# A change to a kernel

A Trainium2 kernel in raw Bass for eight cores. Each change is traced through the code before it is run; then its result is given, and at the end why.

## The inputs

From the reference program:

~~~python
kernel_name = 'mk_seq_preln_d1_jaxref_1024_75665b'
def setup_inputs(seed: int = 0):
    np.random.seed(seed)
    _w = jnp.asarray
    def _L0_attn_setup():
        import jax, jax.numpy as jnp
        import numpy as np
        HEADS = 16
        NUM_CHUNKS = 8
        key = jax.random.key(seed)
        ks = jax.random.split(key, 6)
        B, T, C = (4, 4096, 1024)
        s = 1.0 / np.sqrt(C)
        x = jax.random.normal(ks[0], (B, T, C), jnp.float32)
        Wqkv = jax.random.normal(ks[1], (3 * C, C), jnp.float32) * s
        Wout = jax.random.normal(ks[2], (C, C), jnp.float32) * s
        bout = jnp.zeros((C,), jnp.float32)
        Wl1 = jax.random.normal(ks[3], (64, 1), jnp.float32)
        bl1 = jnp.zeros((64,), jnp.float32)
        Wl2 = jax.random.normal(ks[4], (HEADS, 64), jnp.float32) * 0.125
        bl2 = jnp.zeros((HEADS,), jnp.float32)
        return dict(x=x, Wqkv=Wqkv, Wout=Wout, bout=bout, Wl1=Wl1, bl1=bl1, Wl2=Wl2, bl2=bl2)
    _L0_attn_in = _L0_attn_setup()
    def _L0_ffn_setup():
        import jax, jax.numpy as jnp
        import numpy as np
        HIDDEN_SIZE = 1024
        NUM_EXPERTS = 8
        MOE_INTERMEDIATE_SIZE = 1408
        NUM_EXPERTS_PER_TOK = 2
        SHARED_EXPERT_INTERMEDIATE_SIZE = 2816
        B, T = (2, 1024)
        W_SCALE = 0.02
        key = jax.random.key(seed)
        ks = jax.random.split(key, 8)
        H, E, I, SI = (HIDDEN_SIZE, NUM_EXPERTS, MOE_INTERMEDIATE_SIZE, SHARED_EXPERT_INTERMEDIATE_SIZE)
        return {'x': jax.random.normal(ks[0], (B, T, H), jnp.float32), 'gate_w': jax.random.normal(ks[1], (E, H), jnp.float32) * W_SCALE, 'experts_gate_up': jax.random.normal(ks[2], (E, 2 * I, H), jnp.float32) * W_SCALE, 'experts_down': jax.random.normal(ks[3], (E, H, I), jnp.float32) * W_SCALE, 'shared_gate_w': jax.random.normal(ks[4], (SI, H), jnp.float32) * W_SCALE, 'shared_up_w': jax.random.normal(ks[5], (SI, H), jnp.float32) * W_SCALE, 'shared_down_w': jax.random.normal(ks[6], (H, SI), jnp.float32) * W_SCALE, 'shared_expert_gate_w': jax.random.normal(ks[7], (1, H), jnp.float32) * W_SCALE}
    _L0_ffn_in = _L0_ffn_setup()
    _d = {
        "L0_attn_x": _L0_attn_in["x"],
        "L0_attn_Wqkv": _L0_attn_in["Wqkv"],
        "L0_attn_Wout": _L0_attn_in["Wout"],
        "L0_attn_bout": _L0_attn_in["bout"],
        "L0_attn_Wl1": _L0_attn_in["Wl1"],
        "L0_attn_bl1": _L0_attn_in["bl1"],
        "L0_attn_Wl2": _L0_attn_in["Wl2"],
        "L0_attn_bl2": _L0_attn_in["bl2"],
        "L0_ffn_gate_w": _L0_ffn_in["gate_w"],
        "L0_ffn_experts_gate_up": _L0_ffn_in["experts_gate_up"],
        "L0_ffn_experts_down": _L0_ffn_in["experts_down"],
        "L0_ffn_shared_gate_w": _L0_ffn_in["shared_gate_w"],
        "L0_ffn_shared_up_w": _L0_ffn_in["shared_up_w"],
        "L0_ffn_shared_down_w": _L0_ffn_in["shared_down_w"],
        "L0_ffn_shared_expert_gate_w": _L0_ffn_in["shared_expert_gate_w"],
    }
    _x0 = _d["L0_attn_x"]
    _d["L0_attn_x"] = jax.random.normal(jax.random.fold_in(jax.random.key(seed), 1), (8, 2048, 1024), dtype=_x0.dtype)
    del _x0
    return _d
~~~

## The kernel

This version passes the check below. Parts that the changes do not touch are left out, as marked.

~~~python
import contextlib
import numpy as np
import concourse.bass as bass
import concourse.mybir as mybir
from concourse.bass_utils import run_bass_kernel_spmd
F32 = mybir.dt.float32
BF16 = mybir.dt.bfloat16
I32 = mybir.dt.int32
U32 = mybir.dt.uint32
AF = mybir.ActivationFunctionType
ALU = mybir.AluOpType
AX = mybir.AxisListType
T = 2048
C = 1024
KC = 8
NT = 16
NP = 8
NG = 32
E = 8
I_MOE = 1408
# ... lines 21 to 27 stand in the diff
ROW = sum(NPIECE)
NW = 768
OOB = 4095
CORDER = (1, 6, 2, 5, 3, 4)
B_HI = 0
B_XL = 0
B_XN = 6144
B_WQK = 8192
B_V = 24576
B_LO = 33792
B_WOUT = B_LO
# ... lines 39 to 46 left out
B_WV = B_XNT2 + 8192
# ... lines 48 to 55 left out
K_BI = 23
K_LE = 62
# ... lines 58 to 64 stand in the diff
    d_wqk = nc.dram_tensor("wqk", [128, 16384], F32, kind="ExternalInput")
    d_wv = nc.dram_tensor("wv", [128, 8192], F32, kind="ExternalInput")
    d_wout = nc.dram_tensor("wout", [128, 8192], F32, kind="ExternalInput")
    d_ffnw = [nc.dram_tensor(f"ffnw{q}", [NW, NPIECE[q]], F32, kind="ExternalInput")
              for q in range(3)]
    d_edw = nc.dram_tensor("edw", [256, ROW], F32, kind="ExternalInput")
    d_shw = nc.dram_tensor("shw", [256, ROW], F32, kind="ExternalInput")
    d_gw = nc.dram_tensor("gw", [128, KC * NE], F32, kind="ExternalInput")
    d_bout = nc.dram_tensor("boutp", [128, C], F32, kind="ExternalInput")
    d_idn = nc.dram_tensor("idn", [128, 128], F32, kind="ExternalInput")
    d_onesf = nc.dram_tensor("onesf", [128, 128], F32, kind="ExternalInput")
    d_ups = nc.dram_tensor("ups", [128, 128], F32, kind="ExternalInput")
    d_wl1t = nc.dram_tensor("wl1t", [1, 64], F32, kind="ExternalInput")
# ... lines 78 to 90 stand in the diff
    IDB = nc.alloc_sbuf_tensor("idb", [128, 128], BF16)
    UPS = nc.alloc_sbuf_tensor("upss", [128, 128], BF16)
    GW = nc.alloc_sbuf_tensor("gwsb", [128, KC * NE], F32)
    LGA = nc.alloc_sbuf_tensor("lga", [128, NT * NE], F32)
# ... lines 95 to 104 left out
    PB = [nc.alloc_psum_tensor(f"pb{i}", [128, 512], F32) for i in range(8)]
    def bfv(off, n, p=128):
        return BIG[0:p, off:off + n]
    def f32v(off, nf, p=128):
        return BIG[0:p, off:off + 2 * nf].bitcast(F32)
    WQK = bfv(B_WQK, 16384)
    WV = bfv(B_WV, 8192)
    WOUT = bfv(B_WOUT, 8192)
# ... lines 113 to 128 left out
    WS = bfv(0, B_XNT2)
    HI = B_HI
    LO = B_LO
    LOGP = f32v(B_XN2, 2048, 1)
    H1 = f32v(B_XN2 + 4096, 2048, 65)
    def sc(off, n, p=128):
        return BIG[0:p, B_SCR + off:B_SCR + off + n]
    def scf(off, nf, p=128):
        return BIG[0:p, B_SCR + off:B_SCR + off + 2 * nf].bitcast(F32)
# ... lines 138 to 140 left out
    f0 = 13312
    CST = scf(f0, N_CST)
# ... lines 143 to 148 left out
    TE = scf(f0, NBLK * 8)
# ... lines 150 to 154 left out
    MX1, MX2, TM, SGT, RC16, SM16, PO1, PO2 = V16
# ... lines 156 to 159 left out
    NEX, NB, CB, ST8 = V8
    EB = scf(f0, NBLK + 1)
    f0 += 80
    DE = scf(f0, NBLK + 1)
    f0 += 80
    WUP = sc(f0, 80).bitcast(U32)
    f0 += 80
    WDN = sc(f0, 80).bitcast(U32)
# ... lines 168 to 183 stand in the diff
    b1, b2, b3 = [B_XNT2 + i * 4096 for i in (1, 2, 3)]
    XG = [bfv(b1, 1024), bfv(b1 + 1024, 1024)] + [sc(i * 1024, 1024) for i in range(4)]
    XTB = [bfv(b1 + 2048, 1024), bfv(b1 + 3072, 1024)]
# ... lines 187 to 192 stand in the diff
        return ap.rearrange("p (t e) -> p t e", e=e)
    LG3 = v3(LGA[:], NE)
    KDE = CST[:, K_DE:K_DE + 8]
    K128 = CST[:, K_K128:K_K128 + 15]
    KBI = CST[:, K_BI:K_BI + NBLK]
    KLE = v3(CST[:, K_LE:K_LE + 64])
# ... lines 199 to 206 stand in the diff
    assert len(ORDER) == NBLK
    def slot(b):
        return ORDER[b][0]
    def nth(b):
        return ORDER[b][1]
    def blk(b):
        return nth(b) if slot(b) == 0 else NBLK - 1 - nth(b)
    def after(b):
        rest = [j for j in range(b + 1, NBLK) if slot(j) == slot(b)]
        return rest[0] if rest else None
# ... lines 217 to 222 stand in the diff
        return tg * 22 + i
    def sh_base(i):
        return (HI, i) if i < 11 else (LO, i - 11)
    SLICES = [(k, q, c0, c1) for k in range(6) for q, c0, c1 in (
# ... lines 227 to 246 left out
    QC = ((0, 4), (4, 4), (8, 3))
# ... lines 248 to 250 left out
    SCHED = [("ls", 0), ("ls", 1), ("ln", 0), ("lx", 0), ("ls", 2), ("ln", 1), ("lx", 1),
             ("ls", 3), ("ln", 2), ("lx", 2), ("ln", 3), ("lx", 3), ("lam", 0)]
# ... lines 253 to 303 left out
    for kind, lo, hi in (("lx", 0, NT), ("ln", 0, NT), ("ls", 0, NT)):
# ... lines 305 to 309 left out
    for tg in range(4):
        for i in range(22):
# ... lines 312 to 314 left out
            if i == 1 and tg:
                SCHED.append(("sd", tg - 1))
            if tg == 0:
                SCHED += late.get(i, [])
            for at, item in (((0, 8), "soft"), ((0, 12), "top2"), ((1, 4), "ranks"),
# ... lines 320 to 325 stand in the diff
    assert [it[1:] for it in SCHED if it[0] == "fx"] == [
        (t_, hf) for t_ in range(NT) for hf in (0, 1)]
    a_uses, t7_uses = [], []
    for it in SCHED:
        k_ = it[0]
# ... lines 331 to 348 left out
    def o_bank(it):
        return PB[a_of[it] % 2] if it[1] < 12 else PB[4 + it[2]]
    def s_bank(u, hp):
        return PB[3 + (2 * u + hp) % 3]
# ... lines 353 to 366 stand in the diff
        S = {nm: stack.enter_context(nc.semaphore(nm)) for nm in names}
        block = stack.enter_context(nc.Block())
        @block.sync
        def _(eng):
            def load_xl(t):
                if t >= 7:
                    eng.wait_ge(S["ln1"], t - 2)
                eng.dma_start(XL[(t - 4) % 3], d_x[t * 128:(t + 1) * 128, :]
                              ).then_inc(S["sXL%d" % ((t - 4) % 3)], 16)
# ... lines 376 to 383 left out
            def store_x2(t):
                eng.wait_ge(S["x2"], 2 * t + 2)
                eng.dma_start(d_out[t * 128:(t + 1) * 128, :], XR[t % 4]
# ... lines 387 to 389 left out
                              ).then_inc(S["sX%d" % t], 16)
# ... lines 391 to 409 stand in the diff
                elif it[0] == "l2n" and it[1] + 4 < NT:
                    load_xr(it[1] + 4)
            eng.wait_ge(S["sg"], 1)
            eng.wait_ge(S["att"], NG)
# ... lines 414 to 423 stand in the diff
            eng.dma_start(WQK[:, 0:2048], d_wqk[:, 0:2048]).then_inc(S["sQK0"], 16)
            eng.dma_start(WQK[:, 2048:4096], d_wqk[:, 2048:4096]).then_inc(S["sQK1"], 16)
# ... lines 426 to 435 stand in the diff
                k, q, c0, c1 = SLICES[i]
# ... lines 437 to 446 stand in the diff
                eng.wait_ge(S["ke" if which else "qe"], g + 1)
# ... lines 448 to 450 left out
                eng.tensor_tensor(SQ[i % 4], x, x, ALU.mult).then_inc(S["sq"], 1)
            def bound(g):
                eng.wait_ge(S["bm"], 2 * g + 2)
                if g >= 2:
                    eng.wait_ge(S["negb"], g - 1)
# ... lines 456 to 465 stand in the diff
                eng.tensor_tensor(XR[t % 4], XR[t % 4], BOUT, ALU.add
                                  ).then_inc(S["xrb"], 1)
            conv = 0
            for it in SCHED:
# ... lines 470 to 475 left out
                elif it[0] == "step":
                    g = it[1]
                    if 7 <= g < 11:
# ... lines 479 to 501 stand in the diff
                    t = it[1]
# ... lines 503 to 515 left out
                elif it[0] == "sc":
                    tg, i = it[1:]
# ... lines 518 to 564 stand in the diff
                o = (LO if slot(b) else HI) + (0, P1, P2)[q]
                eng.indirect_dma_start(
                    WS[:, o:o + NPIECE[q]], None, d_wb[q][:],
                    bass.IndirectOffsetOnAxis(ap=col, axis=0),
                    bounds_check=last_row, oob_is_err=False
                ).then_inc(S["sW%s%d" % ("abc"[q], slot(b))], 16)
            def scatter(b):
                eng.wait_ge(S["rye"], 2 * b + 2)
                if b:
                    eng.wait_ge(S["sSA"], 16 * b)
# ... lines 575 to 598 stand in the diff
                eng.wait_ge(S["ru"], 3 * b + 1)
# ... lines 600 to 607 left out
                if b:
                    eng.wait_ge(S["rd"], 2 * b)
# ... lines 610 to 615 stand in the diff
            scatter(NBLK - 1)
            eng.wait_ge(S["sSA"], 16 * NBLK)
        @block.tensor
        def _(eng):
            def mm(out, lhsT, rhs, start, stop):
                return eng.matmul(out, lhsT, rhs, start=start, stop=stop,
                                  skip_group_check=True)
# ... lines 623 to 632 left out
            def lam(part):
                if part == 1:
                    eng.wait_ge(S["sLM"], 48)
# ... lines 636 to 646 left out
            def q_or_k(which, g):
                s_, p = g // 8, g % 8
                b = bank_a(("qk"[which], g))
# ... lines 650 to 656 stand in the diff
                           XNT[s_ % 2][:, kc * 512:(kc + 1) * 512], kc == 0, kc == KC - 1)
                m.then_inc(S["kmm" if which else "qmm"], 1)
            def bound(which, g):
# ... lines 660 to 663 left out
                if i == 0:
                    eng.wait_ge(S["sW"], 16)
                mm(PB[2][:], ONESF[:], SQ[i % 4], True, True).then_inc(S["bmm"], 1)
# ... lines 667 to 709 left out
            def v_unit(s_, j):
# ... lines 711 to 717 stand in the diff
                    m = mm(b[:], XNT[s_ % 2][:, x0:x0 + 128], WV[:, o:o + 512],
                           kc == 0, kc == KC - 1)
                m.then_inc(S["vmm"], 1)
            def out_proj(t_, hf):
# ... lines 722 to 724 left out
                else:
                    b = o_bank(("o", t_, hf))
                    if t_ == 12:
                        eng.wait_ge(S["exp"], 4 * NG)
# ... lines 729 to 735 stand in the diff
                           WOUT[:, o:o + 512], kc == 0, kc == KC - 1)
                m.then_inc(S["omm"], 1)
            def s_chunk(tg, i):
                c = i_c(tg, i)
                base, j = sh_base(i)
# ... lines 741 to 747 stand in the diff
                    eng.wait_ge(S["qe"], NG)
# ... lines 749 to 754 left out
                m.then_inc(S["sg"], 1)
# ... lines 756 to 760 left out
                for kc in range(KC):
                    o = base + gu_off(j, kc, 1)
                    m = mm(PB[2 + c % 2][:], WS[:, o:o + 128],
                           XNT2[tg][:, kc * 512:(kc + 1) * 512], kc == 0, kc == KC - 1)
# ... lines 765 to 777 stand in the diff
                    t, hf = j // 2, j % 2
                    if i >= 4:
                        eng.wait_ge(S["sde"], i - 3)
# ... lines 781 to 787 left out
            def ranks():
                eng.wait_ge(S["rsel"], 1)
                eng.wait_ge(S["sde"], 8)
                eng.wait_ge(S["sUP"], 16)
                mm(PB[4][:, 0:128], UPS[:], SELT, True, False)
                for s_ in range(1, 16):
                    n = (16 - s_) * 8
                    mm(PB[4][:, s_ * 8:128], ONESF[:], SELT[:, 0:n], False, s_ == 15)
                for t in range(16):
# ... lines 797 to 806 stand in the diff
                    t_ = it[1]
                    o = bank_7(it)[:].bitcast(BF16)
                    if t_ == 0:
                        eng.wait_ge(S["sID"], 16)
# ... lines 811 to 831 left out
                elif k_ == "fx":
# ... lines 833 to 837 left out
                    for i in range(4):
                        c0 = (hf * 4 + i) * 128
# ... lines 840 to 856 left out
            def t_bank(use):
                i = t_of[use]
                if i >= 2:
                    nm, val = t_done(t_uses[i - 2])
                    eng.wait_ge(S[nm], val)
                else:
                    eng.wait_ge(S["sde"], 32)
# ... lines 864 to 871 left out
            def h_t(b, q):
                o = t_bank(("h", b, q))
                eng.wait_ge(S["rh"], 3 * b + q + 1)
                c0, nq = QC[q]
# ... lines 876 to 879 left out
            def gate_up(b, q):
                k = 3 * b + q
                w = QC[q][1] * 128
                base = LO if slot(b) else HI
# ... lines 884 to 890 stand in the diff
                    eng.wait_ge(S["rh"], k - 1)
# ... lines 892 to 895 left out
                for up, bank_ in ((0, gb), (1, ub)):
                    for kc in range(KC):
                        o = base + gu_off(4 * q, kc, up)
                        m = mm(bank_[:, 0:w], xt[:, kc * 128:(kc + 1) * 128],
                               WS[:, o:o + w], kc == 0, kc == KC - 1)
# ... lines 901 to 907 stand in the diff
                        eng.wait_ge(S["rye"], 2 * b - 1 + hf)
                    else:
                        eng.wait_ge(S["sde"], 32)
# ... lines 911 to 931 left out
        def _(eng):
# ... lines 933 to 942 left out
            def lam_a(part):
# ... lines 944 to 946 left out
                elif part == 1:
                    eng.wait_ge(S["sLM"], 48)
# ... lines 949 to 952 left out
                else:
                    eng.wait_ge(S["l2"], 1)
                    act(LCOL[:], PB[3][:, 0:256], AF.Exp, scale=-1.0).then_inc(S["lexp"], 1)
            for it in SCHED:
# ... lines 957 to 1022 left out
                elif k_ == "soft":
                    eng.wait_ge(S["ge"], NT)
                    eng.wait_ge(S["rd1"], 1)
                    act(SGT, LG3[:, :, 8], AF.Exp, scale=-1.0).then_inc(S["rsg"], 1)
                    act(EX, T1, AF.Exp).then_inc(S["rex"], 1)
                elif k_ == "sc":
                    c = i_c(*it[1:])
                    eng.wait_ge(S["sg"], c + 1)
                    if c >= 2:
                        eng.wait_ge(S["sh"], c - 1)
                    act(SGB[c % 2], PB[c % 2][:], AF.Silu).then_inc(S["ssil"], 1)
# ... lines 1034 to 1056 left out
        def _(eng):
            def tt_(out, a, b, op):
                return eng.tensor_tensor(out, a, b, op)
            def ts1(out, a, s, op):
                return eng.tensor_single_scalar(out, a, s, op)
            def red(out, a, op):
                return eng.tensor_reduce(out, a, AX.X, op)
            def over_t(a):
                return a.unsqueeze(1).broadcast_to((128, 16, 8))
# ... lines 1066 to 1079 left out
            SC3, T13, OH13, OH23, POS3, EX3 = [
                v3(a) for a in (SC, T1, OH1, OH2, POS, EX)]
            def top2():
                eng.wait_ge(S["rsg"], 1)
# ... lines 1084 to 1086 left out
                eng.wait_ge(S["rex"], 1)
# ... lines 1088 to 1115 left out
                tt_(SELT, OH1, OH2, ALU.add).then_inc(S["rsel"], 1)
            def places():
                eng.wait_ge(S["rrk"], 1)
# ... lines 1119 to 1135 left out
                tt_(CB, CB, ST8, ALU.subtract)
                eng.drain()
                tt_(CB, CB, KG39, ALU.add)
# ... lines 1139 to 1162 stand in the diff
                eng.drain()
                red(EB[:, 0:n], v3(TE), ALU.add)
                eng.drain()
                ts1(EB[:, 0:n], EB[:, 0:n], 7.0, ALU.min)
# ... lines 1167 to 1176 left out
                eng.drain().then_inc(S["rtab"], 1)
            def s_sum(i):
# ... lines 1179 to 1182 left out
                ts1(xa_of(t)[:, hf * 512:(hf + 1) * 512], PB[4 + i % 4][:],
                    SGT[:, t:t + 1], ALU.mult).then_inc(S["sde"], 1)
            for it in SCHED:
                k_ = it[0]
                if k_ == "lam":
                    if it[1] == 0:
                        eng.wait_ge(S["iota"], 1)
                        ts1(LOGP, LOGP, 1.0, ALU.add).then_inc(S["ip1"], 1)
# ... lines 1191 to 1220 left out
                elif k_ == "k":
# ... lines 1222 to 1226 left out
                    eng.tensor_copy(KR[g % 3], PB[a_of[it] % 2][:]).then_inc(S["ke"], 1)
# ... lines 1228 to 1237 left out
                elif k_ == "av":
# ... lines 1239 to 1247 left out
                    tt_(ATN[g % 2][:, c * 256:(c + 1) * 256].rearrange(
                            "p (a d) -> p a d", d=64),
                        ps[:, :, 0:64], RC[:].unsqueeze(2).broadcast_to((128, 4, 64)),
                        ALU.mult).then_inc(S["atn"], 1)
# ... lines 1252 to 1269 left out
                elif k_ == "o":
# ... lines 1271 to 1274 left out
                    tt_(x, o_bank(it)[:], x, ALU.add).then_inc(S["x2"], 1)
# ... lines 1276 to 1281 left out
                elif k_ == "soft":
                    eng.wait_ge(S["ge"], NT)
                    eng.wait_ge(S["sCN"], 32)
                    red(MX1, LG3[:, :, 0:8], ALU.max)
                    eng.drain()
                    tt_(T13, LG3[:, :, 0:8], over_e(MX1), ALU.subtract).then_inc(S["rd1"], 1)
                elif k_ == "top2":
# ... lines 1289 to 1294 stand in the diff
                    c = i_c(*it[1:])
# ... lines 1296 to 1304 left out
            def h_evict(b, q):
                c0, nq = QC[q]
# ... lines 1307 to 1312 left out
            def h_mul(b, q):
                k = 3 * b + q
                c0, nq = QC[q]
# ... lines 1316 to 1318 left out
                    eng.wait_ge(S["ht"], k - 2)
# ... lines 1320 to 1326 stand in the diff
                        eng.wait_ge(S["sSA"], 16 * (b - 3))
# ... lines 1328 to 1335 stand in the diff
                    h_evict(b - 1, 2)
# ... lines 1337 to 1354 left out
def prep_in_maps(inputs):
# ... lines 1356 to 1369 left out
    for hf in (0, 1):
        cols = slice(hf * I_MOE, (hf + 1) * I_MOE)
# ... lines 1372 to 1374 left out
    for e in range(E + 2):
# ... lines 1376 to 1378 left out
        rowsw[e * 128:(e + 1) * 128] = np.concatenate(parts + [_chunked_fm(dnt[e])], axis=1)
    cst = np.zeros((128, N_CST), np.float32)
    cst[:, K_DE:K_DE + 8] = 8 - np.arange(8)
    cst[:, K_K128:K_K128 + 15] = 128 * np.arange(1, 16)
# ... lines 1383 to 1395 stand in the diff
        ffnw1=np.ascontiguousarray(rowsw[128:896, P1:P2]),
        ffnw2=np.ascontiguousarray(rowsw[128:896, P2:ROW]),
        edw=np.concatenate([rowsw[0:128], rowsw[896:1024]], axis=0),
        shw=np.ascontiguousarray(rowsw[1024:]),
        gw=_chunked_fm(np.concatenate([g["L0_ffn_gate_w"],
                                       g["L0_ffn_shared_expert_gate_w"].reshape(1, C)],
                                      axis=0).T),
        boutp=np.ascontiguousarray(np.broadcast_to(g["L0_attn_bout"], (128, C))),
        idn=np.eye(128, dtype=np.float32),
        onesf=np.ones((128, 128), np.float32),
        ups=np.triu(np.ones((128, 128), np.float32), 1),
# ... lines 1407 to 1413 stand in the diff
    return o[0:T]
# ... lines 1415 to 1420 left out
    return np.stack(outs, axis=0).astype(np.float32)
~~~

## The check

Each version is built for the chip and then run in the instruction-level simulator with its race detector on. The run must end, and the outputs must be finite and agree with the reference within bounds. A version can fail by a data race, a semaphore race, a deadlock, NaN or inf, wrong values, a read of memory that it has not written, or a refusal by the build. The simulator fills memory that was never written with NaN and refuses most reads of bytes that still belong to an earlier tile.

## Change 1, to the kernel above

~~~diff
--- before.py
+++ after.py
@@ -21,7 +21,7 @@
 NE = 9
 NCORE = 8
 NBLK = 39
-SPL = 20
+SPL = 21
 NPIECE = (8192, 14336, 11264)
 P1 = NPIECE[0]
 P2 = NPIECE[0] + NPIECE[1]
@@ -58,7 +58,9 @@
 K_ROWM = 126
 K_GE = 127
 K_G39 = 135
-N_CST = 144
+K_NT = 143
+K_PT = 144
+N_CST = 146
 def build_nc():
     nc = bass.Bass("TRN2", target_bir_lowering=False)
     d_x = nc.dram_tensor("x", [T, C], F32, kind="ExternalInput")
@@ -78,13 +80,13 @@
     d_bl1 = nc.dram_tensor("bl1c", [64, 1], F32, kind="ExternalInput")
     d_wl2t = nc.dram_tensor("wl2t", [65, 16], F32, kind="ExternalInput")
     d_cst = nc.dram_tensor("cst", [128, N_CST], F32, kind="ExternalInput")
-    d_rows = nc.dram_tensor("rows0", [128, 64], I32, kind="ExternalInput")
-    d_tab0 = nc.dram_tensor("tab0", [NBLK * 128, 2], I32, kind="ExternalInput")
+    d_rows = nc.dram_tensor("rows0", [128, 16], I32, kind="ExternalInput")
+    d_iota = nc.dram_tensor("iota0", [128, 128], F32, kind="ExternalInput")
+    d_val = nc.dram_tensor("val0", [128, 192], F32, kind="ExternalInput")
     d_zero = nc.dram_tensor("zrows", [128, C], F32, kind="ExternalInput")
     d_out = nc.dram_tensor("out", [T + 128, C], F32, kind="ExternalOutput")
     d_wb = [nc.dram_tensor(f"wb{q}", [NW, NPIECE[q]], BF16) for q in range(2)] + [d_ffnw[2]]
     d_xn = nc.dram_tensor("xnd", [T + 128, C], BF16)
-    d_tab = nc.dram_tensor("tabd", [NBLK * 128, 2], I32)
     BIG = nc.alloc_sbuf_tensor("big", [128, B_END], BF16)
     IDN32 = nc.alloc_sbuf_tensor("idn32", [128, 128], F32)
     ONESF = nc.alloc_sbuf_tensor("onesf_sb", [128, 128], BF16)
@@ -168,16 +170,23 @@
     f0 += 80
     TE2 = scf(f0, NBLK + 1)
     f0 += 80
-    PIDX = sc(f0, 64).bitcast(U32)
+    ROWSU = sc(f0, 32).bitcast(U32)
+    ROWSI = sc(f0, 32).bitcast(I32)
+    f0 += 32
+    BLS = scf(f0, 32)
     f0 += 64
-    ROWSI = sc(f0, 128).bitcast(I32)
-    ROWSF = sc(f0, 128).bitcast(F32)
-    ROWSU = sc(f0, 128).bitcast(U32)
+    SLS = scf(f0, 32)
+    f0 += 64
+    W32 = scf(f0, 32)
+    f0 += 64
+    VAL = sc(f0, 192)
+    f0 += 192
+    IOB = sc(f0, 128)
     f0 += 128
-    IXW = sc(f0, 4 * NBLK)
-    IXI = IXW.bitcast(U32)
-    IXF = IXW.bitcast(F32)
-    f0 += 4 * NBLK
+    IXU = sc(f0, 80).bitcast(U32)
+    f0 += 80
+    IXW = scf(f0, NBLK + 1)
+    f0 += 80
     SELT = sc(f0, 128)
     f0 += 128
     assert B_SCR + f0 <= B_END, (B_SCR + f0, B_END)
@@ -187,6 +196,9 @@
     HB = bfv(b2, I_MOE)
     HTB = bfv(b2 + 2048, I_MOE)
     YB = [f32v(b3, 1024), f32v(b3 + 2048, 1024), scf(4096, 1024), scf(6144, 1024)]
+    OHS = [bfv(b1 + i * 1664, 512) for i in (0, 1)]
+    OHB = [bfv(b1 + i * 1664 + 512, 4 * NBLK) for i in (0, 1)]
+    TBR = [bfv(b1 + i * 1664 + 704, 24 * NBLK) for i in (0, 1)]
     def xa_of(t):
         return XA[t % 2] if t < 14 else YB[t - 14]
     def v3(ap, e=8):
@@ -199,8 +211,10 @@
     KROWM = CST[:, K_ROWM:K_ROWM + 1]
     KGE = CST[:, K_GE:K_GE + 8]
     KG39 = CST[:, K_G39:K_G39 + 8]
+    KNT = CST[:, K_NT:K_NT + 1]
+    KPT = CST[:, K_PT:K_PT + 1]
     ORDER = [(0, 0), (0, 1), (0, 2)]
-    for k in range(SPL - 1):
+    for k in range(NBLK - SPL):
         ORDER.append((1, k))
         if k + 3 < SPL:
             ORDER.append((0, k + 3))
@@ -217,6 +231,11 @@
     def may_need(b):
         j = blk(b)
         return range(1, min(j, 6) + 1) if slot(b) == 0 else range(max(1, j - 31), 7)
+    def cols(c0, c1):
+        n = -(-(c1 - c0) // 4096)
+        w = (c1 - c0) // n
+        return [(c0 + i * w, c0 + (i + 1) * w) for i in range(n)]
+    NPC = [len(cols(0, n)) for n in NPIECE]
     def xl_of(t):
         return XR[t] if t < 4 else XL[(t - 4) % 3]
     def i_c(tg, i):
@@ -320,6 +339,12 @@
                              ((1, 6), "places"), ((1, 10), "steps")):
                 if (tg, i) == at:
                     SCHED.append((item,))
+            if tg == 2 and 4 <= i < 12:
+                SCHED.append(("tb", i - 4))
+            if tg == 2 and 5 <= i < 13:
+                SCHED.append(("tm", i - 5))
+            if (tg, i) == (2, 14):
+                SCHED.append(("tf",))
     SCHED.append(("sd", 3))
     for kind in ("l2", "l2n", "g"):
         assert [it[1] for it in SCHED if it[0] == kind] == list(range(NT)), kind
@@ -353,14 +378,14 @@
     names = ("sIN", "sQK0", "sQK1", "sQK2", "sQK3", "sWV", "sWO", "sW", "sPA",
              "sPB", "sPC", "sLA", "sLB", "sLC", "sXL0", "sXL1", "sXL2", "sX0", "sX1", "sX2", "sX3",
              "sXR0", "sXR1", "sXR2", "sXR3", "sS20", "sS21", "sS22", "sS23", "sBO", "sXN0", "sXN1", "sZ", "sZP",
-             "sCN", "sTS", "sIX", "sG0", "sG1", "sG2", "sG3", "sG4", "sG5", "sID", "sUP", "sLM", "sWa0", "sWa1", "sWb0", "sWb1",
+             "sCN", "sCB", "sG0", "sG1", "sG2", "sG3", "sG4", "sG5", "sID", "sUP", "sLM", "sWa0", "sWa1", "sWb0", "sWb1",
              "sWc0", "sWc1", "sSA", "sSH0", "sSH1",
              "sCV0", "sCV1", "sCV2", "sCV3", "sCV4", "sCV5",
              "iota", "ip1", "logp", "l1", "rel", "hone", "l2", "lexp", "lcol",
              "ls", "ln1", "lx", "lxe", "qmm", "qe", "kmm", "ke", "sq", "bmm", "bm", "prd",
              "negb", "st", "exp", "av", "atn", "atm", "att", "vmm", "ve", "omm", "x2", "xrb",
              "l2s", "ln2", "fx", "fxe", "gmm", "ge", "xc",
-             "rd1", "rex", "rsg", "rsel", "rrk", "rpos", "rtab",
+             "rd1", "rex", "rsg", "rsel", "rrk", "rpos", "rtab", "tbd", "tm", "tf",
              "sg", "su", "ssil", "sh", "sd", "sde",
              "xt", "xte", "rg", "ru", "rsil", "rh", "ht", "hte", "rd", "rye")
     with contextlib.ExitStack() as stack:
@@ -391,19 +416,17 @@
             for (dst, src) in ((WL1T[:], d_wl1t[:]), (BL1[:], d_bl1[:]),
                                (WL2T[:], d_wl2t[:])):
                 eng.dma_start(dst, src).then_inc(S["sLM"], 16)
+            for t in (4, 5, 6):
+                load_xl(t)
             for (dst, src) in ((IDN32[:], d_idn[:]), (GW[:], d_gw[:])):
                 eng.dma_start(dst, src).then_inc(S["sIN"], 16)
             for it in SCHED:
-                if it[0] == "ln" and it[1] == 1:
-                    for t in (4, 5, 6):
-                        load_xl(t)
-                elif it[0] == "ln" and 4 <= it[1] < NT - 3:
+                if it[0] == "ln" and 4 <= it[1] < NT - 3:
                     load_xl(it[1] + 3)
                 elif it[0] == "step" and it[1] == 5:
                     eng.dma_start(BOUT, d_bout[:]).then_inc(S["sBO"], 16)
                     for t in range(4):
                         load_xr(t)
-                    eng.dma_start(d_tab[:], d_tab0[:]).then_inc(S["sZ"], 16)
                     eng.dma_start(d_out[T:T + 128, :], d_zero[:]).then_inc(S["sZ"], 16)
                 elif it[0] == "o" and it[2] == 1:
                     store_x2(it[1])
@@ -414,10 +437,6 @@
             eng.wait_ge(S["lxe"], NT)
             eng.dma_start(CST, d_cst[:]).then_inc(S["sCN"], 16)
             eng.dma_start(ROWSI, d_rows[:]).then_inc(S["sCN"], 16)
-            eng.wait_ge(S["sTS"], 512)
-            eng.dma_start(IXW.bitcast(I32).rearrange("p (b k) -> p b k", k=2),
-                          d_tab[:].rearrange("(b p) k -> p b k", p=128)
-                          ).then_inc(S["sIX"], 16)
         @block.gpsimd
         def _(eng):
             eng.dma_start(IDB[:], d_idn[:]).then_inc(S["sID"], 16)
@@ -426,10 +445,13 @@
             eng.dma_start(ONESF[:], d_onesf[:]).then_inc(S["sW"], 16)
             eng.iota(LOGP, [[1, T]], channel_multiplier=0,
                      allow_small_or_imprecise_dtypes=True).then_inc(S["iota"], 1)
-            eng.dma_start(WV, d_wv[:]).then_inc(S["sWV"], 16)
+            for c0, c1 in cols(0, 8192):
+                eng.dma_start(WV[:, c0:c1], d_wv[:, c0:c1]).then_inc(S["sWV"], 16)
             eng.dma_start(WQK[:, 4096:8192], d_wqk[:, 4096:8192]).then_inc(S["sQK2"], 16)
-            eng.dma_start(WQK[:, 8192:16384], d_wqk[:, 8192:16384]).then_inc(S["sQK3"], 16)
-            eng.dma_start(WOUT, d_wout[:]).then_inc(S["sWO"], 16)
+            for c0, c1 in cols(8192, 16384):
+                eng.dma_start(WQK[:, c0:c1], d_wqk[:, c0:c1]).then_inc(S["sQK3"], 16)
+            for c0, c1 in cols(0, 8192):
+                eng.dma_start(WOUT[:, c0:c1], d_wout[:, c0:c1]).then_inc(S["sWO"], 16)
             eng.dma_start(UPS[:], d_ups[:]).then_inc(S["sUP"], 16)
             eng.dma_start(d_xn[T:T + 128, :], d_zero[:]).then_inc(S["sZP"], 16)
             def convert(i):
@@ -437,10 +459,13 @@
                 rows = slice((CORDER[k] - 1) * 128, CORDER[k] * 128)
                 eng.dma_start(d_wb[q][rows, c0:c1], d_ffnw[q][rows, c0:c1]
                               ).then_inc(S["sCV%d" % k], 16)
+            def load_w(o, src, c0, c1, sem):
+                for a, b in cols(c0, c1):
+                    eng.dma_start(bfv(o + a, b - a), src[:, a:b]).then_inc(S[sem], 16)
             def add_shared(t):
                 eng.wait_ge(S["sde"], 2 * t + 2)
                 eng.indirect_dma_start(
-                    d_out[:], bass.IndirectOffsetOnAxis(ap=ROWSU[:, 4 * t:4 * t + 1], axis=0),
+                    d_out[:], bass.IndirectOffsetOnAxis(ap=ROWSU[:, t:t + 1], axis=0),
                     xa_of(t), None, compute_op=ALU.add).then_inc(S["sSH%d" % (t % 2)], 16)
             def square(which, g):
                 i = 2 * g + which
@@ -456,10 +481,10 @@
                 eng.tensor_tensor(PRD[g % 2][:], MXB[g % 2][:, 0:2], MXB[g % 2][:, 2:4],
                                   ALU.mult).then_inc(S["prd"], 1)
             def gather(b):
-                k = 2 * blk(b)
+                k = blk(b)
                 eng.indirect_dma_start(
                     XG[b % 6], None, d_xn[:],
-                    bass.IndirectOffsetOnAxis(ap=IXI[:, k:k + 1], axis=0)
+                    bass.IndirectOffsetOnAxis(ap=IXU[:, k:k + 1], axis=0)
                 ).then_inc(S["sG%d" % (b % 6)], 16)
             def add_bout(t):
                 eng.wait_ge(S["sXR%d" % (t % 4)], 16 * (t // 4 + 1))
@@ -479,23 +504,20 @@
                         if g == 7:
                             eng.wait_ge(S["sBO"], 16)
                         add_bout(g - 7)
-                    if 2 <= g < 26:
+                    if 8 <= g < 32 and g % 2 == 0:
                         eng.wait_ge(S["st"], 2 * (g - 1))
                         convert(conv)
                         conv += 1
                     if g == 24:
                         eng.wait_ge(S["ln1"], NT)
                         eng.wait_ge(S["lx"], NT)
-                        eng.dma_start(bfv(B_HI, P1), d_shw[0:128, 0:P1]
-                                      ).then_inc(S["sPA"], 16)
+                        load_w(HI, d_shw[0:128, :], 0, P1, "sPA")
                     if g == 32:
                         eng.wait_ge(S["kmm"], NG)
-                        eng.dma_start(bfv(B_HI + P1, P2 - P1), d_shw[0:128, P1:P2]
-                                      ).then_inc(S["sPB"], 16)
+                        load_w(HI, d_shw[0:128, :], P1, P2, "sPB")
                     if g == 34:
                         eng.wait_ge(S["av"], 64)
-                        eng.dma_start(bfv(B_HI + P2, ROW - P2), d_shw[0:128, P2:ROW]
-                                      ).then_inc(S["sPC"], 16)
+                        load_w(HI, d_shw[0:128, :], P2, ROW, "sPC")
                 elif it[0] == "o" and it[2] == 1 and 4 <= it[1] + 2 < NT:
                     add_bout(it[1] + 2)
                 elif it[0] == "l2n":
@@ -518,47 +540,40 @@
                     c = i_c(tg, i)
                     if c == 3:
                         eng.wait_ge(S["omm"], 32)
-                        eng.dma_start(bfv(B_LO, P1), d_shw[128:256, 0:P1]
-                                      ).then_inc(S["sLA"], 16)
+                        load_w(LO, d_shw[128:256, :], 0, P1, "sLA")
                     if c == 5:
                         eng.wait_ge(S["ln2"], NT)
                         for k in range(4):
                             eng.wait_ge(S["sS2%d" % k], 64)
-                        eng.dma_start(bfv(B_LO + P1, P2 - P1), d_shw[128:256, P1:P2]
-                                      ).then_inc(S["sLB"], 16)
+                        load_w(LO, d_shw[128:256, :], P1, P2, "sLB")
                     if c == 7:
                         eng.wait_ge(S["ge"], NT)
                         eng.wait_ge(S["xc"], NT)
                         eng.wait_ge(S["sXN0"], 128)
                         eng.wait_ge(S["sXN1"], 128)
-                        eng.dma_start(bfv(B_LO + P2, ROW - P2), d_shw[128:256, P2:ROW]
-                                      ).then_inc(S["sLC"], 16)
-                    if i in ((12, 15, 18), (2, 5, 8, 11, 14), (2, 5, 8, 11), ())[tg]:
+                        load_w(LO, d_shw[128:256, :], P2, ROW, "sLC")
+                    if i in ((12, 14, 16, 18, 20), tuple(range(2, 20, 2)), tuple(range(2, 20, 2)), (2,))[tg]:
                         eng.wait_ge(S["sg"], c - 1)
                         convert(conv)
                         conv += 1
+                    if c == 10:
+                        eng.wait_ge(S["sg"], 8)
+                        eng.dma_start(IOB, d_iota[:]).then_inc(S["sCB"], 16)
+                        eng.dma_start(VAL, d_val[:]).then_inc(S["sCB"], 16)
                     if c == 77:
                         eng.wait_ge(S["su"], 77)
-                        eng.dma_start(WS[:, HI:HI + P1], d_edw[0:128, 0:P1]
-                                      ).then_inc(S["sWa0"], 16)
-                        eng.dma_start(WS[:, HI + P1:HI + P2], d_edw[0:128, P1:P2]
-                                      ).then_inc(S["sWb0"], 16)
-                        eng.wait_ge(S["sIX"], 16)
+                        load_w(HI, d_edw[0:128, :], 0, P1, "sWa0")
+                        load_w(HI, d_edw[0:128, :], P1, P2, "sWb0")
+                        eng.wait_ge(S["tf"], 1)
                         eng.wait_ge(S["sZP"], 16)
                         gather(0)
                         gather(1)
                 elif it[0] == "sd" and it[1] < 3:
                     if it[1] == 0:
                         eng.wait_ge(S["sCN"], 32)
+                        eng.wait_ge(S["sZ"], 16)
                     for t in range(4):
                         add_shared(4 * it[1] + t)
-                elif it[0] == "places":
-                    eng.wait_ge(S["rpos"], 1)
-                    eng.wait_ge(S["sZ"], 32)
-                    for j in range(32):
-                        eng.indirect_dma_start(
-                            d_tab[:], bass.IndirectOffsetOnAxis(ap=PIDX[:, j:j + 1], axis=0),
-                            ROWSI[:, 2 * j:2 * j + 2], None).then_inc(S["sTS"], 16)
             last_row = eng.to_reg(NW - 1)
             def weights(b, q):
                 col = WDN[:, blk(b):blk(b) + 1] if slot(b) else WUP[:, blk(b) - 1:blk(b)]
@@ -575,24 +590,18 @@
                 else:
                     eng.wait_ge(S["sSH0"], 128)
                     eng.wait_ge(S["sSH1"], 128)
-                k = 2 * blk(b)
+                k = blk(b)
                 eng.indirect_dma_start(
-                    d_out[:], bass.IndirectOffsetOnAxis(ap=IXI[:, k:k + 1], axis=0),
+                    d_out[:], bass.IndirectOffsetOnAxis(ap=IXU[:, k:k + 1], axis=0),
                     YB[b % 4], None, compute_op=ALU.add).then_inc(S["sSA"], 16)
             eng.wait_ge(S["su"], 88)
-            eng.dma_start(WS[:, LO:LO + P1], d_edw[128:256, 0:P1]).then_inc(S["sWa1"], 16)
-            for t in (12, 13):
+            load_w(LO, d_edw[128:256, :], 0, P1, "sWa1")
+            load_w(LO, d_edw[128:256, :], P1, P2, "sWb1")
+            for t in range(12, 16):
                 add_shared(t)
-            eng.dma_start(WS[:, LO + P1:LO + P2], d_edw[128:256, P1:P2]
-                          ).then_inc(S["sWb1"], 16)
-            for t in (14, 15):
-                add_shared(t)
-            eng.dma_start(WS[:, HI + P2:HI + ROW], d_edw[0:128, P2:ROW]
-                          ).then_inc(S["sWc0"], 16)
+            load_w(HI, d_edw[0:128, :], P2, ROW, "sWc0")
             for b in range(2, 5):
                 gather(b)
-            eng.dma_start(WS[:, LO + P2:LO + ROW], d_edw[128:256, P2:ROW]
-                          ).then_inc(S["sWc1"], 16)
             eng.wait_ge(S["rtab"], 1)
             for b in range(NBLK):
                 nb = after(b)
@@ -610,6 +619,8 @@
                     if after(b - 1):
                         weights(after(b - 1), 2)
                     scatter(b - 1)
+                if b == 2:
+                    load_w(LO, d_edw[128:256, :], P2, ROW, "sWc1")
                 if nb:
                     eng.wait_ge(S["ru"], 3 * b + 3)
                     weights(nb, 1)
@@ -650,7 +661,8 @@
                 if which == 0:
                     eng.wait_ge(S["lxe"], 4 * s_ + 4)
                     if s_ == 0:
-                        eng.wait_ge(S["sQK%d" % (0, 1, 2, 2, 3, 3, 3, 3)[p]], 16)
+                        k_ = (0, 1, 2, 2, 3, 3, 3, 3)[p]
+                        eng.wait_ge(S["sQK%d" % k_], 32 if k_ == 3 else 16)
                 for kc in range(KC):
                     o = p * 2048 + which * 1024 + kc * 128
                     m = mm(b[:], WQK[:, o:o + 128],
@@ -711,7 +723,7 @@
                 t, hf = j // 2, j % 2
                 b = bank_a(("v", s_, j))
                 eng.wait_ge(S["lxe"], 4 * s_ + t + 1)
-                eng.wait_ge(S["sWV"], 16)
+                eng.wait_ge(S["sWV"], 32)
                 for kc in range(KC):
                     o = kc * 1024 + hf * 512
                     x0 = kc * 512 + t * 128
@@ -729,7 +741,7 @@
                     else:
                         eng.wait_ge(S["x2"], 2 * t_ + hf - 1)
                 eng.wait_ge(S["att"], 8 * (s_ + 1))
-                eng.wait_ge(S["sWO"], 16)
+                eng.wait_ge(S["sWO"], 32)
                 for kc in range(KC):
                     o = kc * 1024 + hf * 512
                     m = mm(b[:], ATT[(8 * s_ + kc) % 16][:, t * 128:(t + 1) * 128],
@@ -741,7 +753,8 @@
                 if i == 0:
                     eng.wait_ge(S["xc"], 4 * tg + 4)
                 if tg == 0 and i in (0, 4, 11, 15):
-                    eng.wait_ge(S[{0: "sPA", 4: "sPB", 11: "sLA", 15: "sLB"}[i]], 16)
+                    eng.wait_ge(S[{0: "sPA", 4: "sPB", 11: "sLA", 15: "sLB"}[i]],
+                                16 * NPC[i % 11 // 4])
                 if c >= 2:
                     eng.wait_ge(S["ssil"], c - 1)
                 else:
@@ -765,13 +778,15 @@
                 m.then_inc(S["su"], 1)
             def s_down(tg):
                 if tg == 0:
-                    eng.wait_ge(S["sPC"], 16)
-                    eng.wait_ge(S["sLC"], 16)
+                    eng.wait_ge(S["sPC"], 16 * NPC[2])
+                    eng.wait_ge(S["sLC"], 16 * NPC[2])
                     eng.wait_ge(S["x2"], 32)
                     eng.wait_ge(S["atn"], 2 * NG)
                     eng.wait_ge(S["ge"], NT)
                 elif tg == 1:
                     eng.wait_ge(S["rpos"], 1)
+                elif tg == 2:
+                    eng.wait_ge(S["tf"], 1)
                 eng.wait_ge(S["sh"], 22 * tg + 22)
                 for j in range(8):
                     i = tg * 8 + j
@@ -797,10 +812,21 @@
                     m = mm(PB[4][:, 128:136], ONESF[:], SELT[:, t * 8:(t + 1) * 8],
                            t == 0, t == 15)
                 m.then_inc(S["rrk"], 1)
+            def table(n):
+                eng.wait_ge(S["tbd"], n + 1)
+                if n == 0:
+                    eng.wait_ge(S["sde"], 16)
+                for i in range(4):
+                    m = mm(PB[4][:, 0:6 * NBLK], OHS[n % 2][:, i * 128:(i + 1) * 128],
+                           TBR[n % 2][:, i * 6 * NBLK:(i + 1) * 6 * NBLK],
+                           n + i == 0, n == 7 and i == 3)
+                m.then_inc(S["tm"], 1)
             for it in SCHED:
                 k_ = it[0]
                 if k_ == "lam":
                     lam(it[1])
+                elif k_ == "tm":
+                    table(it[1])
                 elif k_ == "at":
                     turn(it[1])
                 elif k_ == "lx":
@@ -884,7 +910,7 @@
                 if q == 0:
                     eng.wait_ge(S["xte"], b + 1)
                 if q < 2:
-                    eng.wait_ge(S["sW%s%d" % ("ab"[q], slot(b))], 16 * (nth(b) + 1))
+                    eng.wait_ge(S["sW%s%d" % ("ab"[q], slot(b))], 16 * (nth(b) + NPC[q]))
                 gb, ub = (PB[0], PB[1]) if k % 2 == 0 else (PB[2], PB[3])
                 if k >= 2:
                     eng.wait_ge(S["rsil"], k - 1)
@@ -901,7 +927,7 @@
                     m.then_inc(S["ru" if up else "rg"], 1)
             def down(b):
                 base = LO if slot(b) else HI
-                eng.wait_ge(S["sWc%d" % slot(b)], 16 * (nth(b) + 1))
+                eng.wait_ge(S["sWc%d" % slot(b)], 16 * (nth(b) + NPC[2]))
                 eng.wait_ge(S["hte"], 3 * b + 3)
                 for hf in (0, 1):
                     if b:
@@ -1139,24 +1165,71 @@
                 eng.drain()
                 tt_(ST8, CB, NB, ALU.subtract)
                 eng.drain()
-                ts1(NEX, ST8, 128.0, ALU.mult)
-                eng.drain()
-                tt_(POS3, v3(PB[4][:, 0:128]), over_t(NEX), ALU.add)
-                eng.drain()
-                tt_(T13, OH13, POS3, ALU.mult)
-                eng.drain()
-                red(PO1, T13, ALU.add)
-                tt_(OH13, OH23, POS3, ALU.mult)
-                eng.drain()
-                red(PO2, OH13, ALU.add)
-                eng.drain()
-                pix = PIDX.rearrange("p (t k) -> p t k", k=2)
-                eng.tensor_copy(pix[:, :, 0], PO1)
-                eng.tensor_copy(pix[:, :, 1], PO2)
-                rw = ROWSF.rearrange("p (t k c) -> p t k c", k=2, c=2)
-                eng.tensor_copy(rw[:, :, 0, 1], MX1)
-                eng.tensor_copy(rw[:, :, 1, 1], MX2)
+                rank = v3(PB[4][:, 0:128])
+                bls, sls, w32, val = [
+                    a_.rearrange("p (t k) -> p t k", k=2) if a_ is not VAL else
+                    a_.rearrange("p (j v) -> p j v", v=6) for a_ in (BLS, SLS, W32, VAL)]
+                cm = TE[:, 0:240].rearrange("p (t j) -> p t j", j=15)
+                for k, oh in ((0, OH13), (1, OH23)):
+                    tt_(T13, oh, rank, ALU.mult)
+                    tt_(POS3, oh, over_t(ST8), ALU.mult)
+                    eng.drain()
+                    red(PO1, T13, ALU.add)
+                    red(PO2, POS3, ALU.add)
+                    eng.drain()
+                    tt_(cm, K128.unsqueeze(1).broadcast_to((128, 16, 15)),
+                        PO1.unsqueeze(2).broadcast_to((128, 16, 15)), ALU.is_le)
+                    eng.drain()
+                    red(TM, cm, ALU.add)
+                    eng.drain()
+                    tt_(bls[:, :, k], PO2, TM, ALU.add)
+                    eng.scalar_tensor_tensor(sls[:, :, k], TM, -128.0, PO1,
+                                             ALU.mult, ALU.add)
+                    eng.tensor_copy(w32[:, :, k], MX1 if k == 0 else MX2)
+                    eng.drain()
+                eng.wait_ge(S["sCB"], 32)
+                for v_ in (2, 3, 4):
+                    eng.tensor_copy(val[:, :, v_], W32)
+                    eng.drain()
+                    if v_ < 4:
+                        tt_(W32, W32, val[:, :, v_], ALU.subtract)
+                        eng.drain()
                 eng.drain().then_inc(S["rpos"], 1)
+            def table(n):
+                if n >= 2:
+                    eng.wait_ge(S["tm"], n - 1)
+                j = slice(4 * n, 4 * n + 4)
+                ohs = OHS[n % 2].rearrange("p (j s) -> p j s", s=128)
+                ohb = OHB[n % 2].rearrange("p (j b) -> p j b", b=NBLK)
+                tt_(ohb, KBI.unsqueeze(1).broadcast_to((128, 4, NBLK)),
+                    BLS[:, j].unsqueeze(2).broadcast_to((128, 4, NBLK)), ALU.is_equal)
+                tt_(ohs, IOB.unsqueeze(1).broadcast_to((128, 4, 128)),
+                    SLS[:, j].unsqueeze(2).broadcast_to((128, 4, 128)), ALU.is_equal)
+                eng.drain()
+                val = VAL.rearrange("p (j v) -> p j v", v=6)
+                for i in range(4):
+                    m = tt_(TBR[n % 2][:, i * 6 * NBLK:(i + 1) * 6 * NBLK].rearrange(
+                                "p (v b) -> p v b", b=NBLK),
+                            ohb[:, i, :].unsqueeze(1).broadcast_to((128, 6, NBLK)),
+                            val[:, 4 * n + i, :].unsqueeze(2).broadcast_to((128, 6, NBLK)),
+                            ALU.mult)
+                eng.drain().then_inc(S["tbd"], 1)
+            def slots():
+                n = NBLK
+                eng.wait_ge(S["tm"], 8)
+                eng.tensor_copy(TE[:, 0:6 * n], PB[4][:, 0:6 * n])
+                eng.drain()
+                eng.scalar_tensor_tensor(TE2[:, 0:n], TE[:, n:2 * n], 128.0, TE[:, 0:n],
+                                         ALU.mult, ALU.add)
+                eng.tensor_scalar(DE[:, 0:n], TE[:, 5 * n:6 * n], KNT, KPT,
+                                  ALU.mult, ALU.add)
+                tt_(IXW[:, 0:n], TE[:, 2 * n:3 * n], TE[:, 3 * n:4 * n], ALU.add)
+                eng.drain()
+                tt_(TE2[:, 0:n], TE2[:, 0:n], DE[:, 0:n], ALU.add)
+                tt_(IXW[:, 0:n], IXW[:, 0:n], TE[:, 4 * n:5 * n], ALU.add)
+                eng.drain()
+                eng.tensor_copy(IXU[:, 0:n], TE2[:, 0:n])
+                eng.drain().then_inc(S["tf"], 1)
             def steps():
                 n = NBLK
                 tt_(v3(TE), over_b(CB), over_be(KBI), ALU.is_le)
@@ -1289,6 +1362,10 @@
                     top2()
                 elif k_ == "places":
                     places()
+                elif k_ == "tb":
+                    table(it[1])
+                elif k_ == "tf":
+                    slots()
                 elif k_ == "steps":
                     steps()
                 elif k_ == "sc":
@@ -1320,7 +1397,7 @@
                 tt_(HB[:, c0 * 128:(c0 + nq) * 128], SGB[k % 2][:, 0:nq * 128],
                     PB[1 + 2 * (k % 2)][:, 0:nq * 128], ALU.mult).then_inc(S["rh"], 1)
             def y_evict(b):
-                k = 2 * blk(b) + 1
+                k = blk(b)
                 for hf in (0, 1):
                     eng.wait_ge(S["rd"], 2 * b + hf + 1)
                     if b >= 4:
@@ -1328,8 +1405,7 @@
                     elif b < 2:
                         eng.wait_ge(S["sSH%d" % b], 128)
                     ts1(YB[b % 4][:, hf * 512:(hf + 1) * 512], PB[6 + hf][:],
-                        IXF[:, k:k + 1], ALU.mult).then_inc(S["rye"], 1)
-            eng.wait_ge(S["sIX"], 16)
+                        IXW[:, k:k + 1], ALU.mult).then_inc(S["rye"], 1)
             for b in range(NBLK):
                 h_mul(b, 0)
                 if b:
@@ -1383,13 +1459,15 @@
     cst[:, K_BI:K_BI + NBLK] = np.arange(NBLK)
     cst[:, K_LE:K_LE + 64] = np.tril(np.ones((8, 8))).reshape(1, 64)
     cst[:, K_ROWM] = np.arange(128) - 128 - OOB
+    cst[:, K_NT] = -(T + np.arange(128))
+    cst[:, K_PT] = T + np.arange(128)
     cst[:, K_GE:K_GE + 8] = np.arange(8) >= 3
     cst[:, K_G39:K_G39 + 8] = NBLK * (np.arange(8) >= 3)
-    tok = np.arange(T, dtype=np.int32).reshape(16, 128).T
-    rows0 = np.zeros((128, 16, 2, 2), np.int32)
-    rows0[:, :, :, 0] = tok[:, :, None]
-    tab0 = np.zeros((NBLK * 128, 2), np.int32)
-    tab0[:, 0] = T + np.arange(NBLK * 128) % 128
+    rows0 = np.ascontiguousarray(np.arange(T, dtype=np.int32).reshape(16, 128).T)
+    val0 = np.zeros((128, 16, 2, 6), np.float32)
+    val0[:, :, :, 0] = np.arange(128)[:, None, None]
+    val0[:, :, :, 1] = np.arange(16)[None, :, None]
+    val0[:, :, :, 5] = 1.0
     shared = dict(
         wqk=wqk, wv=_chunked_fm(wqkv[2 * C:3 * C].T), wout=_chunked_fm(g["L0_attn_Wout"].T),
         ffnw0=np.ascontiguousarray(rowsw[128:896, 0:P1]),
@@ -1407,7 +1485,8 @@
         wl1t=np.ascontiguousarray(g["L0_attn_Wl1"].T),
         bl1c=np.ascontiguousarray(g["L0_attn_bl1"].reshape(64, 1)),
         wl2t=np.concatenate([g["L0_attn_Wl2"].T, g["L0_attn_bl2"].reshape(1, 16)], axis=0),
-        cst=cst, rows0=rows0.reshape(128, 64), tab0=tab0,
+        cst=cst, rows0=rows0, val0=val0.reshape(128, 192),
+        iota0=np.ascontiguousarray(np.broadcast_to(np.arange(128, dtype=np.float32), (128, 128))),
         zrows=np.zeros((128, C), np.float32))
     return [dict(shared, x=np.ascontiguousarray(x[b])) for b in range(NCORE)]
 def unpack_out(o):
~~~

### Trace

1. The hunks in order.
- `SPL` 20→21. The constants gain `K_NT` and `K_PT`.
- DRAM: `tab0` and `tabd` go; `iota0` and `val0` come; `rows0` becomes [128, 16].
- Scratch: `PIDX` and the wide `IXW` go; `ROWSU`, `BLS`, `SLS`, `W32`, `VAL`, `IOB`, `IXU` and a new `IXW` come. `OHS`, `OHB`, `TBR` lie on `b1`.
- `ORDER` runs over `NBLK - SPL`. `cols` and `NPC` are new.
- `SCHED` gains `tb`, `tm`, `tf`. Semaphores `sTS` and `sIX` go; `sCB`, `tbd`, `tm`, `tf` come.
- Sync: earlier `load_xl`; the table round trip goes.
- GpSimd: loads split by `cols`/`load_w`; `convert` spread differently; `gather`/`scatter` use `IXU`; the table scatters go.
- PE: wait counts scaled by `NPC`; new `table(n)` into `PB[4]`.
- DVE: `places` rewritten; `table` and `slots` added; `y_evict` reads `IXW`.
- Host: `val0`, `iota0`, new constants.

2. `ORDER`: 3 entries, then k = 0..17 each adds `(1, k)` and, as k+3 < 21 throughout, `(0, k + 3)`. That is 3 + 18 + 18 = 39 = `NBLK`. Slot 0 holds 21 blocks and slot 1 holds 18. The assert holds.

3. New scratch sizes. `BLS`, `SLS` and `W32` are 32 fp32, hence 64 bf16 columns each, and `f0` adds 64 each time. `VAL` is 192 = 32·6. `IXU` has 40 words in 80 columns, enough for 39. On `b1`: `OHS` 512, `OHB` 156 (512..668), `TBR` 936 (704..1640), stride 1664; the second set ends at 3304 < 4096. All fit.

4. Are the `b1` bytes free at `tb`? `b1` is the second 4096-column block, `XNT2[1]`, read by the gate and up matmuls of tg = 1. `("tb", 0)` follows the DVE's `sc` work through at least (2,3), whose products need `su` counts beyond tg = 1. PE runs its matmuls in program order. `gather(0)`, which writes `XG[0]` over the same bytes, waits `S["tf"], 1`, and `slots` waits `tm` ≥ 8. This closes.

5. PSUM for `table`: n = 0..7, four matmuls each, 234 columns of `PB[4]`, start only at `n + i == 0`. From tg = 1 to `s_down(3)`, the bank's other writers are `ranks` at (1,4) and `s_down`. `table(0)` waits `sde` 16, which covers both evictions from tg 0 and 1. `s_down(2)` waits `tf` before reusing the bank, and `slots` copies the bank before `tf`. The chunks between them use `PB[0]` to `PB[3]`. No second group clears the bank's bits in the middle, which the Trainium skill's PSUM page names as the hazard. This holds.

6. Could `tb` and `tm` deadlock? DVE `table(n)` waits `tm` ≥ n−1, and PE `table(n)` waits `tbd` ≥ n+1. `tb` n stands at i = n+4, `tm` n at i = n+5, and `tf` at i = 14 after `tm` 7 at i = 12. Each wait points backwards. `IOB` and `VAL` are loaded at c = 10 after `sg` ≥ 8, and `places` waits `sCB` ≥ 32. There is no cycle.

7. `places`: `PO1` becomes the rank and `PO2` the expert's first block; `TM` counts 128 multiples ≤ rank, 0..15. `bls = PO2 + TM` and `sls = rank − 128·TM`. `cm` uses 240 fp32 of the 312 in `TE`. Drains lie between dependent operations, including before `TM` and the sums are rewritten. The weight is split into three bf16 parts that `slots` re-adds in fp32. The token is 128·tile + partition; an empty slot gets `T + p`, a filled one cancels it through `KNT`. Indices are exact.

8. Converts: even g in 8..30 give 12, plus 5 + 9 + 9 + 1 = 24, so 36. The old code gave 24 + 3 + 5 + 4 = 36. Equal.

9. The split itself:
`n = -(-(c1 - c0) // 4096)`, `w = (c1 - c0) // n`, `[(c0 + i * w, c0 + (i + 1) * w) ...]`.
For 8192: n = 2, w = 4096, full cover. For 14336: n = 4, w = 3584, sum 14336. For 11264: 11264/4096 = 2.75, n = 3, w = 11264 // 3 = 3754, and 3·3754 = 11262. No remainder term exists. With P2 = 22528 and `ROW` = 33792, `cols(P2, ROW)` gives [22528, 26282), [26282, 30036), [30036, 33790). Columns 33790 and 33791 are never loaded.

10. Do the counts hide it? `NPC` = [2, 4, 3]. `s_down` waits `16 * NPC[2]` = 48 on `sPC` and `sLC`, and three pieces post 48. `down` waits `16 * (nth(b) + NPC[2])`: 48 for the first block, 64 after one indirect load. The waits are met, so nothing stops and the PE reads the whole piece.

11. What reads columns 33790 and 33791? The host packs the down weights by `_chunked_fm(dnt[e])` at the end of the row: 11 chunks of 1024. The missing two are output columns 1022 and 1023 of the eleventh chunk, on all 128 partitions. `s_down` contracts over 22 chunks, so for every token, output columns 1022 and 1023 take 128 bad weights from HI and 128 from LO. The matmul lines are left out, but the passing code loaded the whole 11264 columns for them. The first routed block of each slot loses the same two columns through `d_edw`; later blocks use `indirect_dma_start` with full `NPIECE`.

12. What lies in those bytes? In HI they are the last two columns before `B_LO`, within 24576..33792 that starts at `B_V`. That span is 9216 = 8·1152 columns. V evidently carries a ones column: `ps[:, :, 0:64]` is scaled by `RC`. Eight token tiles of 16·65 columns fill 8320, and 16·72 fills 9216 with padding; in either layout the last columns can be slack. The exact views are left out. Never-written bytes hold NaN, and NaN times any activation makes the shared output NaN in columns 1022 and 1023. If the bytes hold stale V or ones instead, values near 1 stand where weights near 0.02 belong, giving errors of order 1 there.

13. Remaining places. `sWc1` now loads at b = 2, before slot 1's first block at b = 3; its old contents were last read by `s_down(3)`, covered by `add_shared(15)` waiting `sde` 32. `sQK3`, `sWV` and `sWO` become 32 for two pieces each. `sZ` drops to one transfer, waited at 16 before `add_shared`. These close.

14. Ranking: the truncated split is certain on every schedule and reaches all tokens; table, semaphores and banks hold. Failure through two output columns is forecast. The open point is whether the unloaded tail was ever written: NaN if slack, finite wrong values if stale. The span at `B_V`, wider than V with 65 columns a head needs, favours NaN slightly.

Verdict before the run: it produces NaN or inf (chance of passing: 4 in 100).

### Result

The version read memory that it had not written, or went out of bounds.

~~~text
RuntimeError: Attempt to read data for sbuf tensor big (id: 6) accessed memory that's partially uninitialized
~~~

## Trying a fix

Steps 9 to 12 found it. The message's partially uninitialized tensor `big` (id: 6) fits columns 33790 and 33791, dropped by `cols` for 11264; it prints no address. The last piece must end at `c1`; mending `cols` cures the shared and `d_edw` loads together.

~~~diff
--- before.py
+++ after.py
@@ -235,5 +235,5 @@
         n = -(-(c1 - c0) // 4096)
         w = (c1 - c0) // n
-        return [(c0 + i * w, c0 + (i + 1) * w) for i in range(n)]
+        return [(c0 + i * w, c1 if i == n - 1 else c0 + (i + 1) * w) for i in range(n)]
     NPC = [len(cols(0, n)) for n in NPIECE]
     def xl_of(t):
~~~

The 11264-column range now splits into 3754, 3754 and 3756, ending at `ROW`; no piece exceeds 4096. The splits of 8192 and 14336 stay as they were, and `NPC` stays [2, 4, 3], so every wait count still fits. No space or semaphore is added. The remaining risk is a fault behind the first one, in the new table path or the reordered loads, whose waits and sizes close in the printed lines. Chance of passing: 87 in 100.

The patched version passed the check.

The pass confirms that the two unloaded columns were the only fault the check could meet; the patched version was not run on a chip. The patch cures the fault: the last piece now ends at `c1`, so the whole down weights arrive. It gives up nothing of the change, since piece counts and waits stay as they were. The other users of `cols` divide evenly, so no other place needs mending.

## Why change 1 failed

A count of finished pieces tells how many transfers ended, not which columns they covered. The rule that decides the case is the check's: a matmul's read of memory never written is refused. Before the change one `dma_start` per range, such as `d_shw[0:128, P2:ROW]`, ran to `ROW` with no division in between. The message names no instruction; likely it is the shared down matmul, whose lines are left out.

A chip would be harmed as well (not run): by the code, the true weights never arrive, so whatever lies in those bytes is multiplied into two output columns.

The trace in hindsight. The cause was right, reached in steps 9 to 11; the predicted symptom was not. The verdict's "it produces NaN or inf" is false: the simulator refused the read of uninitialized `big` first. Step 12's "makes the shared output NaN" and step 14's leaning towards NaN fall with it, since the run stopped at the read. Step 1 lists `ROWSU` among the views that come, but it stood in the old code and only shrank from 128 columns to 32. The result settles step 12's doubt this far: some byte read was never written, so not all of the tails held stale data. Which tail remains open. Step 11 limits the routed harm to the first block of each slot, which is too narrow: `ffnw2` and so `d_wb[2]` hold only experts 1 to 6, so further blocks of expert 0 in slot 0, or of expert 7 in slot 1, get no down weights from it and would keep the same bad tail. Step 12 guessed the V layout. Step 4 rested on left-out DVE `sc` waits, and step 11 on left-out matmul lines. The patched version passing supports the simulator side of steps 4 to 8 and 13, which found no other fault.

To carry over. When one transfer is split into equal pieces by integer division, multiply width by count for every length used: a semaphore count of pieces reaches its target even when the last columns were never copied.
